# A change to a kernel

A Trainium2 kernel in Tile. Each change is traced through the code before it is run; then its result is given, and at the end why.

## The kernel

This version passes the check below. Parts that the changes do not touch are left out, as marked.

~~~python
from contextlib import ExitStack, nullcontext
import concourse.bass as bass
import concourse.tile as tile
from concourse import mybir
from concourse._compat import with_exitstack
from concourse.masks import make_identity
FP = mybir.dt.float32
BF = mybir.dt.bfloat16
I32 = mybir.dt.int32
AF = mybir.ActivationFunctionType
ALU = mybir.AluOpType
AX = mybir.AxisListType
PSUM = bass.MemoryType.PSUM
DRAM = bass.MemoryType.DRAM
P = 128
EPS = 1e-5
HC = 32
GT = 4
SB = 2
BASE = 0x40000000
SIGN = -0x80000000
# ... lines 22 to 31 stand in the diff
class Piece:
    def __init__(self, name, start, row, cap, first, second):
        self.name, self.start, self.row, self.n = name, start, row, row * P
        self.cap, self.first, self.second = cap, first, second
# ... lines 36 to 61 left out
):
    nc = tc.nc
    N, D = x.shape
    E = src.shape[0]
    H = gw1.shape[1]
    NX = rw2.shape[1]
    FH = ew1.shape[2]
    CB = D // P
    assert D == 2 * P and H == P and FH == D and rw1.shape[1] == P
    W = D + 2
    NTILE = -(-N // P)
    NGRP = -(-NTILE // GT)
    NBLK = -(-NTILE // SB)
    TROWS = -(-(N + P) // P) * P
    BN = SB * P
    assert N < 1 << LOW
    cold = [Piece("a", 98304, 256, 12, 7, 4), Piece("c", 131072, 512, 23, 12, 9)]
    hot = [Piece("b", 0, 512, 23, 23, 0), Piece("e", 65536, 256, 12, 12, 0)]
# ... lines 80 to 83 left out
    HOT = 12
    READ = [range(0, 6), range(5, HOT)]
    NTHR = NBLK - 1
    def hot_range(blk, i, d):
        p = hot[i]
        per = min(BN, N - blk * BN) / N
        def bound(k, sign):
            at = min(max(E * (P * k / N) ** 0.5 - p.start, 0.0), p.n) * per
            return at + sign * 5 * at**0.5
# ... lines 93 to 98 stand in the diff
        for g in range(NGRP):
            t0 = g * GT
            nt = min(GT, NTILE - t0)
            rows = min(GT * P, N - t0 * P)
            if rows % P:
                assert nt == 1, "the rows that don't fill a tile make a group of their own"
            yield g, t0, nt, rows, min(P, rows)
    const = ctx.enter_context(tc.tile_pool(name="const", bufs=1))
    dram = ctx.enter_context(tc.tile_pool(name="dram", bufs=1, space=DRAM))
    y_rows = dram.tile([N, TERMS * W], BF, name="y_rows")
# ... lines 109 to 114 stand in the diff
    nc.vector.memset(dn, 0.0)
    ident = const.tile([P, P], FP, name="ident")
    make_identity(nc, ident)
    eps_t = const.tile([P, 1], FP, name="eps_t")
    nc.vector.memset(eps_t, EPS)
    ones = const.tile([P, P], FP, name="ones")
    nc.vector.memset(ones, 1.0)
    count = const.tile([P, BN], BF, name="count")
    nc.gpsimd.iota(count, pattern=[[1, BN]], base=0, channel_multiplier=0, allow_small_or_imprecise_dtypes=True)
    thr = const.tile([P, NTHR], FP, name="thr")
    nc.gpsimd.iota(thr, pattern=[[-BN, NTHR]], base=-BN, channel_multiplier=0, allow_small_or_imprecise_dtypes=True)
    nc.vector.tensor_scalar(thr, thr, 0.5, None, op0=ALU.add)
    first_d = const.tile([P, HOT], FP, name="first_d")
    nc.gpsimd.iota(first_d, pattern=[[P, HOT]], base=0, channel_multiplier=0, allow_small_or_imprecise_dtypes=True)
    def column(ap, n, name):
        t = const.tile([P, n], FP, name=name)
# ... lines 131 to 138 stand in the diff
    p_t = ctx.enter_context(tc.tile_pool(name="e_pt", bufs=1, space=PSUM))
    sps = tc.tile_pool(name="s_ps", bufs=2, space=PSUM)
    sq_ps = sps.__enter__()
    wn = ctx.enter_context(tc.tile_pool(name="e_w", bufs=3))
    gp = ctx.enter_context(tc.tile_pool(name="e_g", bufs=GBUF))
    hp1 = ctx.enter_context(tc.tile_pool(name="e_h", bufs=5))
    csp = ctx.enter_context(tc.tile_pool(name="e_c", bufs=HELD))
    srt = tc.tile_pool(name="srt", bufs=1)
    sp_small = srt.__enter__()
    row_i = sp_small.tile([P, 1], I32, name="row_i")
    nc.gpsimd.iota(row_i, pattern=[[0, 1]], base=0, channel_multiplier=1)
# ... lines 150 to 220 left out
    def turned(p, k, name):
        o = pool_of(p).tile([P, p.row], FP, name=f"{name}_{p.name}", bufs=2)
        for c0 in range(0, p.row, 4 * P):
            n = min(4 * P, p.row - c0)
            ps = sq_ps.tile([P, 4 * P], FP, name="turn")
# ... lines 226 to 269 left out
    starts = const.tile([P, len(pieces), NBLK], I32, name="starts")
    nc.vector.memset(starts, 0)
    def starts_of(i0):
        i1, n = i0 + 1, 1
        ps = sq_ps.tile([P, 4 * P], FP, name="turn")
        pc = ps[:, : n * NTHR]
        nc.tensor.matmul(pc, ones, cnts[:, i0:i1], start=True, stop=True)
        for i in range(i0, i1):
            nc.vector.tensor_scalar(
# ... lines 279 to 285 stand in the diff
    nc.scalar.dma_start(gw2_t, gw2)
# ... lines 287 to 294 stand in the diff
    nw = n_work.__enter__()
    groups = list(node_groups())
    def x_load(g):
        if g >= len(groups):
            return None
        _, t0, nt, rows, r = groups[g]
        xs = nw.tile([P, GT, D], FP, name=f"xs{g % 2}", bufs=2)
        nc.sync.dma_start(xs[:r, :nt], x[t0 * P : t0 * P + rows].rearrange("(t p) d -> p t d", p=r))
        return xs
    few = [nw.tile([P, NFEW], I32, name=nm) for nm in ("src_c", "dst_c")]
# ... lines 305 to 312 left out
    before = const.tile([P, P], BF, name="before")
    other = const.tile([P, 1], FP, name="other")
    nc.gpsimd.iota(other, pattern=[[0, 1]], base=N, channel_multiplier=1, allow_small_or_imprecise_dtypes=True)
    nc.gpsimd.iota(before, pattern=[[1, P]], base=0, channel_multiplier=-1, allow_small_or_imprecise_dtypes=True)
    nc.vector.tensor_scalar(before, before, 0.0, None, op0=ALU.is_lt)
    zero = nw.tile([P, W], FP, name="zero")
    nc.vector.memset(zero, 0.0)
    def other_loads():
# ... lines 321 to 323 left out
        for t, ap in zip(few, (src, dst)):
            nc.sync.dma_start(t[:, :whole], ap[FEW : FEW + whole * P].rearrange("(p t) -> p t", t=whole))
            if E > FEW + whole * P:
                rest = E - FEW - whole * P
                nc.sync.dma_start(t[:rest, whole:], ap[FEW + whole * P :].rearrange("(p t) -> p t", t=1))
        for t in range(TROWS // P):
            nc.sync.dma_start(table[t * P : (t + 1) * P], zero)
            yield 0, 1000
    rstd_n = nw.tile([P, NTILE], FP, name="rstd_n")
    shift_n = nw.tile([P, NTILE], FP, name="shift_n")
    def deviations():
        mv = nw.tile([P, NTILE, 2], FP, name="mv")
        nc.vector.memset(mv[:, NTILE - 1], 1.0)
        xs = [x_load(g) for g in range(4)]
        for g, t0, nt, rows, r in groups:
            for j in range(nt):
                st = nw.tile([P, 6], FP, name="st", bufs=2)
                nc.vector.bn_stats(st[:r], xs[g][:r, j])
                nc.vector.bn_aggr(mv[:r, t0 + j], st[:r])
                yield 500, 0
            xs.append(x_load(g + 4))
        nc.scalar.activation(rstd_n, mv[:, :, 1], AF.Sqrt, bias=eps_t)
        yield 0, 2500
# ... lines 347 to 354 stand in the diff
    for h in range(P // HC):
        nc.vector.memset(one_head[h * HC : (h + 1) * HC, h * HC : (h + 1) * HC], 1.0)
        nc.vector.memset(head_of[h * HC : (h + 1) * HC, h : h + 1], 1.0)
    nc.vector.scalar_tensor_tensor(centre, one_head, -1.0 / HC, ident, op0=ALU.mult, op1=ALU.add)
# ... lines 359 to 383 left out
    def few_edges():
        got = {}
        def gather(i):
            if i < NFEW:
                r = min(P, E - FEW - i * P)
                gt = gp.tile([P, TERMS, W], BF, name="gt")
                nc.gpsimd.indirect_dma_start(
                    out=gt[:r].rearrange("p k w -> p (k w)"),
                    out_offset=None,
                    in_=y_rows,
                    in_offset=bass.IndirectOffsetOnAxis(ap=few[1][:r, i : i + 1], axis=0),
                )
                got[i] = r, gt
        gather(0)
        gather(1)
        for i in range(NFEW):
# ... lines 400 to 402 left out
            ps = p_t.tile([P, GT * P], FP, name="pT")
# ... lines 404 to 409 left out
            nc.gpsimd.indirect_dma_start(
                out=table,
                out_offset=bass.IndirectOffsetOnAxis(ap=few_row[:r, i : i + 1], axis=0),
                in_=sm[:r],
                in_offset=None,
# ... lines 415 to 418 left out
        for g, t0, nt, rows, r in groups[line::2]:
# ... lines 420 to 477 left out
        def __init__(self, steps, before=()):
            self.steps, self.before, self.due, self.open = steps, before, 0.0, True
    clock = [0.0]
    def run(lines, until=None):
        while True:
# ... lines 483 to 490 left out
            try:
                busy, wait = next(a.steps)
                clock[0] += busy
                a.due = clock[0] + wait
# ... lines 495 to 507 left out
        def load(g):
            if g < len(groups):
                _, t0, nt, rows, r = groups[g]
                xts[g] = hw.tile([P, GT, CB, P], FP, name="xt", bufs=3)
                nc.sync.dma_start(xts[g][:, :nt, :, :r], xnT_d[t0 : t0 + nt, :, :, :r].rearrange("t p c n -> p t c n"))
        load(0)
        yield 0, 3000
        for g, t0, nt, rows, r in groups:
# ... lines 516 to 544 left out
        for g, t0, nt, rows, r in groups:
# ... lines 546 to 578 left out
            s_row = p_t.tile([P, GT * P], FP, name="pT")
# ... lines 580 to 622 left out
        line_d.due = 12000.0
        line_l.due = 16000.0
        for a in line_u[1:]:
            a.before = lines_y
        line_t.before = line_u[0].before = [line_l]
        first_lines = [line_l, line_d] + lines_y + [line_a, line_u[0], line_t]
        while any(a.open for a in first_lines):
# ... lines 630 to 643 left out
        pT = p_t.tile([P, GT * P], FP, name="pT")
# ... lines 645 to 659 left out
    for i, (blk, ps) in enumerate(passes):
# ... lines 661 to 669 left out
    for at, (i, half, j, _, _) in enumerate(steps_c):
# ... lines 671 to 676 left out
    class Cold:
        def __init__(self, sorted_to):
            self.made, self.done, self.loaded, self.sorted_to = 0, 0, 0, sorted_to
            self.wt, self.keys, self.gts, self.hot = {}, {}, {}, {}
            self.sums, self.parts = {}, {}
            self.load(0)
            self.load(1)
        def load(self, i):
            while self.loaded <= min(i, len(passes) - 1):
                blk, ps = passes[self.loaded]
                for p in ps:
                    self.sorted_to(p)
                self.wt[self.loaded] = window_load(blk, ps, "a")
                self.loaded += 1
# ... lines 691 to 696 left out
        def make(self):
# ... lines 698 to 704 left out
            if (i, j) not in self.gts:
                gt = gp.tile([P, TERMS, W], BF, name="gt")
                nc.gpsimd.indirect_dma_start(
# ... lines 708 to 710 left out
                    in_offset=bass.IndirectOffsetOnAxis(ap=dsts[:, j : j + 1], axis=0),
# ... lines 712 to 727 left out
        def step(self):
# ... lines 729 to 738 left out
            if stop:
                blk, ps = passes[i]
# ... lines 741 to 755 left out
    with tc.manual_schedule(engines=ORDERED):
# ... lines 757 to 761 left out
        due = clock[0]
        while line_c.open:
            cold_edges.step()
            clock[0] += 200.0
            due = max(due + 2200.0, clock[0])
            run(beside, due)
    n_work.__exit__(None, None, None)
    wp = ctx.enter_context(tc.tile_pool(name="x_w", bufs=1, side="right"))
    rw1_t = wp.tile([P, CB, P], FP, name="rw1_t")
    nc.scalar.dma_start(rw1_t, rw1.rearrange("(c p) h -> p c h", p=P))
    rw2_t = wp.tile([P, NX], FP, name="rw2_t")
    nc.scalar.dma_start(rw2_t, rw2)
    rb1_t = column(rb1, 1, "rb1_t")
# ... lines 775 to 780 stand in the diff
    for i in range(3):
        ew_t.append(wp.tile([P, NX, CB, D], FP, name=f"ew{i}_t"))
    def expert_loads():
        for e in range(NX):
# ... lines 785 to 790 stand in the diff
    )
    up = ctx.enter_context(tc.tile_pool(name="x_u", bufs=2, side="right"))
    def node_load(nt, r, x_rows, xnT_rows):
        u = up.tile([P, GT, D], FP, name="u")
        nc.sync.dma_start(u[:r, :nt], x_rows.rearrange("(t p) d -> p t d", p=r))
# ... lines 796 to 801 stand in the diff
        _, t0, nt, rows, r = groups[g]
        nodes[g] = node_load(nt, r, x[t0 * P : t0 * P + rows], xnT_d[t0 : t0 + nt])
    line_w = Line(expert_loads())
    beside = [line_w, line_u[1], line_q, line_h, line_a2, line_u[2], line_b, line_u[3], line_b2, line_e]
    with tc.manual_schedule(engines=ORDERED):
        load(0)
        while any(a.open for a in beside):
            cold_edges.step()
            clock[0] += 200.0
            due = max(due + 1300.0, clock[0])
# ... lines 812 to 818 left out
    wk = ctx.enter_context(tc.tile_pool(name="x_work", bufs=2, side="right"))
    hp = ctx.enter_context(tc.tile_pool(name="x_h", bufs=2, side="right"))
    p_x = ctx.enter_context(tc.tile_pool(name="x_ps", bufs=3, space=PSUM))
    p_h = ctx.enter_context(tc.tile_pool(name="h_ps", bufs=2, space=PSUM))
    def bank():
        return p_x.tile([P, GT * P], FP, name="px")
    def bank_h():
        return p_h.tile([P, GT * P], FP, name="ph")
    F32NS, BFNS = 1.67, 112.0
    hot_wt = {}
    def hot_counts(blk):
# ... lines 830 to 840 left out
        nc.vector.tensor_scalar(rd, keys, 8, (1 << BLK - 8) - 1, op0=ALU.logical_shift_right, op1=ALU.bitwise_and)
        rdls, c0 = [], 0
        for p, ds in zip(hot, READ):
            rdl = op1.tile([P, len(ds), p.cap], FP, name=f"rdl_{p.name}")
            nc.vector.tensor_tensor(
                rdl,
                rd[:, None, c0 : c0 + p.cap].to_broadcast([P, len(ds), p.cap]),
                first_d[:, ds[0] : ds[-1] + 1, None].to_broadcast([P, len(ds), p.cap]),
                op=ALU.subtract,
            )
# ... lines 851 to 857 stand in the diff
        ends = {d: (min(a for a, t in enumerate(todo) if t[0] == d), max(a for a, t in enumerate(todo) if t[0] == d)) for d in range(HOT)}
        targets, reads = {}, []
        for a, (d, i, j) in enumerate(todo):
            while len(reads) < min(len(todo), a + 5):
                d1, i1, j1 = todo[len(reads)]
                k = 1
                while k < 4 and len(reads) + k < len(todo) and todo[len(reads) + k] == (d1, i1, j1 + k):
                    k += 1
                rdl, c0 = rdls[i1]
                fr = ohp.tile([P, 4, P], BF, name="fr")
# ... lines 868 to 895 left out
    def hot_sums(blk, u):
        tiles = range(blk * SB, min(NTILE, (blk + 1) * SB))
# ... lines 898 to 900 left out
        cn = yield from hot_counts(blk)
# ... lines 902 to 919 left out
    def add_sums(u, cs, t, r):
        nc.vector.tensor_scalar(dn[:r, t, :], cs[:r, D:], 1e-12, None, op0=ALU.max)
        den = wk.tile([P, 1], FP, name="den")
        nc.vector.reciprocal(den[:r], dn[:r, t, 0:1])
        nc.vector.scalar_tensor_tensor(u[:r], cs[:r, :D], den[:r], u[:r], op0=ALU.mult, op1=ALU.add)
    def node_terms(u, xT, nt, r):
        for j in range(nt):
            pm = bank_h()
            for c in range(CB):
                nc.tensor.matmul(
                    pm[:r, c * P : (c + 1) * P], xT[:, j, c, :r], kv[:, c, :], start=True, stop=True
# ... lines 931 to 937 stand in the diff
            nc.vector.bn_stats(st[:r], u[:r, j, :])
            nc.vector.bn_aggr(mv[:r, j, :], st[:r])
            yield 300
        rstd = wk.tile([P, GT], FP, name="rstd")
        nc.scalar.activation(rstd[:r, :nt], mv[:r, :nt, 1], AF.Sqrt, bias=eps_t[:r])
        nc.vector.reciprocal(rstd[:r, :nt], rstd[:r, :nt])
        f = wk.tile([P, GT, D], FP, name="f", bufs=1)
        for j in range(nt):
            nc.vector.tensor_scalar(
                f[:r, j, :], u[:r, j, :], mv[:r, j, 0:1], rstd[:r, j : j + 1], op0=ALU.subtract, op1=ALU.mult
# ... lines 948 to 954 stand in the diff
                nc.tensor.transpose(pT[:, j * P : j * P + r], f[:r, j, c * P : (c + 1) * P], ident[:r, :r])
            nc.scalar.copy(fT[:, c, :rows], pT[:, :rows])
            yield 1500
        ph = bank()
        for c in range(CB):
            nc.tensor.matmul(ph[:, :rows], rw1_t[:, c, :], fT[:, c, :rows], start=(c == 0), stop=(c == CB - 1))
        rh = wk.tile([P, GT * P], FP, name="rh", bufs=1)
        nc.scalar.activation(rh[:, :rows], ph[:, :rows], AF.Relu, bias=rb1_t)
        yield 3000
        pl = bank()[:, : GT * NX].rearrange("p (t e) -> p t e", e=NX)
        for j in range(nt):
            nc.tensor.matmul(pl[:r, j, :], rh[:, j * P : j * P + r], rw2_t, start=True, stop=True)
        def small(name):
            return wk.tile([P, GT, NX], FP, name=name)[:r, :nt]
        def one(name):
            return wk.tile([P, GT], FP, name=name)[:r, :nt]
        def over(a):
            return a[:, :, None].to_broadcast([r, nt, NX])
        def over_t(a):
            return a[:r, None, :].to_broadcast([r, nt, NX])
        lg = small("lg")
        nc.vector.tensor_tensor(lg, pl[:r, :nt], over_t(rb2_t), op=ALU.add)
        mx = one("mx")
        nc.vector.tensor_reduce(mx, lg, axis=AX.X, op=ALU.max)
        nc.vector.tensor_tensor(lg, lg, over(mx), op=ALU.subtract)
        pr = small("pr")
        nc.scalar.activation(pr, lg, AF.Exp)
        se = one("se")
        nc.vector.tensor_reduce(se, pr, axis=AX.X, op=ALU.add)
        nc.vector.reciprocal(se, se)
# ... lines 985 to 994 stand in the diff
            nc.vector.tensor_reduce(at, hot_e, axis=AX.X, op=ALU.max)
            nc.vector.tensor_tensor(hot_e, hot_e, over(at), op=ALU.is_equal)
            if i == 0:
                nc.vector.scalar_tensor_tensor(pr, hot_e, -4.0, pr, op0=ALU.mult, op1=ALU.add)
            tops.append(top)
            hots.append(hot_e)
            yield 1000
# ... lines 1002 to 1092 stand in the diff
                    yield None
                u, xT = nodes[g]
                yield from node_terms(u, xT, nt, r)
                self.terms = g
                self.next_load()
                for blk in range(t0 // SB, -(-(t0 + nt) // SB)):
# ... lines 1099 to 1128 stand in the diff
            for i in (first, 1 - first):
                took = next(lines[i], None)
                if took is not None:
                    if i == first:
                        self.time[i] += took[1]
                    self.spend(took[0])
# ... lines 1135 to 1141 stand in the diff
        credit = 0.0
        while cold_edges.done < len(steps_c):
            if cold_edges.held() < HELD - 2:
                cold_edges.step()
                work.now += TERMS * BFNS
# ... lines 1147 to 1159 stand in the diff
    found = wk.tile([P, 1], FP, name="found")
    nc.vector.tensor_reduce(found, dn[:, :, 1], axis=AX.X, op=ALU.add)
    total = bank()
    nc.tensor.matmul(total[:, 0:1], ones, found, start=True, stop=True)
    nc.vector.tensor_scalar(worst[:, 6:7], total[:, 0:1], float(E), None, op0=ALU.not_equal)
    any_here = wk.tile([P, 1], FP, name="any_here")
    nc.vector.tensor_reduce(any_here, worst, axis=AX.X, op=ALU.max)
    nc.tensor.matmul(total[:, 1:2], ones, any_here, start=True, stop=True)
    any_bad = wk.tile([P, 1], FP, name="any_bad")
    nc.vector.tensor_scalar(any_bad, total[:, 1:2], 1.0, None, op0=ALU.min)
    nc.vector.tensor_copy(bad, any_bad)
    def edges_again(e0, r):
# ... lines 1172 to 1190 left out
        nc.gpsimd.indirect_dma_start(
            out=gt[:r].rearrange("p k w -> p (k w)"),
            out_offset=None,
            in_=y_rows,
            in_offset=bass.IndirectOffsetOnAxis(ap=d_i[:r], axis=0),
        )
        ps = bank()
# ... lines 1198 to 1201 left out
        nc.gpsimd.indirect_dma_start(
            out=table,
            out_offset=bass.IndirectOffsetOnAxis(ap=row[:r], axis=0),
            in_=sm[:r],
            in_offset=None,
            compute_op=ALU.add,
        )
    def nodes_again(t, r):
        u, xT = node_load(1, r, x[bass.ds(t * P, r)], xnT_d[bass.ds(t, 1)])
        for _ in node_terms(u, xT, 1, r):
            pass
        cs = csp.tile([P, W], FP, name="cs")
        nc.sync.dma_start(cs[:r], table[bass.ds(t * P, r)])
        add_sums(u[:, 0], cs, 0, r)
# ... lines 1216 to 1222 stand in the diff
        nc.vector.memset(zero, 0.0)
        for t in range(TROWS // P):
            nc.sync.dma_start(table[t * P : (t + 1) * P], zero)
# ... lines 1226 to 1256 left out
_OUTS = [((6250, 256), "float32")]
def kernel(**inputs):
# ... lines 1259 to 1265 left out
    for name in _INS:
        a = _np.ascontiguousarray(inputs[name])
        arrays[f"in_{name}_dram"] = a
        args.append(nc.dram_tensor(f"in_{name}_dram", a.shape, _mybir.dt.from_np(a.dtype), kind="ExternalInput").ap())
    for i, (shape, dtype) in enumerate(_OUTS):
        dt = _mybir.dt.from_np(_np.dtype(dtype))
        args.append(nc.dram_tensor(f"out_{i}_dram", shape, dt, kind="ExternalOutput").ap())
# ... lines 1273 to 1275 left out
    got = tuple(r.results[0][f"out_{i}_dram"] for i in range(len(_OUTS)))
    return got[0]
~~~

## The check

Each version is built for the chip and then run in the instruction-level simulator with its race detector on. The run must end, and the outputs must be finite and agree with the reference within bounds. A version can fail by a data race, a semaphore race, a deadlock, NaN or inf, wrong values, a read of memory that it has not written, or a refusal by the build. The simulator fills memory that was never written with NaN and refuses most reads of bytes that still belong to an earlier tile. Tile gives a tile its slot at its first write; tiles of one tag take their slots in the order in which the code first writes them, while other ready work may be reordered; a deadlock over slots is found when the kernel is built. The race detector takes semaphore waits and drains, with what follows from them, as order. Queue order serves between TensorE's matmuls and transposes, except in the row-tile case below; on another engine it does not order a compute instruction's write after an earlier compute instruction's read, whatever the distance. It also counts as data races, when nothing orders them, two engines on one PSUM bank and 32-partition quadrant, reads included; two matmuls from different row tiles of one tiling mode into one bank and quadrant; and two Pool instructions in which different Q7 cores both read or both write the same 16 partitions, the cores being counted from each operand's start partition. A wait on an engine's compute instruction covers its earlier compute instructions. Most reads of SBUF or PSUM bytes last written under another tensor's name are refused, padding included.

## Change 1, to the kernel above

~~~diff
--- before.py
+++ after.py
@@ -22,10 +22,10 @@
 LOW = 13
 TERMS = 3
 HB = 12
-GBUF = 19
+GBUF = 16
 AHEAD = 10
-HELD = 14
-LEAD = 5
+HELD = 13
+LEAD = 4
 LAST = 150000.0
 def signed(bits):
     return bits - (1 << 32) if bits >= 1 << 31 else bits
@@ -93,6 +93,9 @@
         lo = 0 if d == READ[i][0] else int(bound(d, -1) // P)
         hi = p.cap if d == READ[i][-1] else -int(-bound(d + 1, 1) // P)
         return max(0, lo), min(p.cap, hi)
+    CHUNKS = [range(0, 6), range(6, NGRP - 2)]
+    DENSE = range(NGRP - 2, NGRP)
+    SLOT = 2 * P
     def rows_of(t):
         return min(P, N - t * P)
     def node_groups():
@@ -109,6 +112,8 @@
     table = dram.tile([TROWS, W], FP, name="table")
     xnT_d = dram.tile([NTILE, P, CB, P], FP, name="xnT_d")
     lists = {p.name: dram.tile([p.n + p.cap * P], FP, name=f"list_{p.name}") for p in pieces}
+    u_d = dram.tile([NTILE, P, D], FP, name="u_d")
+    f_d = dram.tile([NTILE, P, D], FP, name="f_d")
     yh = const.tile([P, HB, TERMS, W], BF, name="yh")
     kv = const.tile([P, CB, P], FP, name="kv")
     dn = const.tile([P, NTILE, 2], FP, name="dn")
@@ -131,8 +136,8 @@
         with nc.allow_non_contiguous_dma(reason="a vector over partitions"):
             nc.scalar.dma_start(t, ap.rearrange("(n p) -> p n", p=P))
         return t
-    def spread(ap, n, name):
-        t = const.tile([P, n], FP, name=name)
+    def spread(ap, n, name, pool=const):
+        t = pool.tile([P, n], FP, name=name)
         nc.scalar.dma_start(t, bass.AP(tensor=ap.tensor, offset=ap.offset, ap=[[0, P], [1, n]]))
         return t
     p_u = ctx.enter_context(tc.tile_pool(name="e_pu", bufs=2, space=PSUM))
@@ -279,7 +284,7 @@
                 starts[:, i, 1:], pc[:, (i - i0) * NTHR : (i - i0 + 1) * NTHR], -0.5, 0.5 * pieces[i].n,
                 op0=ALU.mult, op1=ALU.add,
             )
-    gw1_t = const.tile([P, CB, H], FP, name="gw1_t")
+    gw1_t = sp_small.tile([P, CB, H], FP, name="gw1_t")
     nc.scalar.dma_start(gw1_t, gw1.rearrange("(c p) h -> p c h", p=P))
     gb1_t = column(gb1, 1, "gb1_t")
     gw2_t = const.tile([P, 1], FP, name="gw2_t")
@@ -287,8 +292,8 @@
     gb2_t = spread(gb2, 1, "gb2_t")
     klw_t = column(klw.rearrange("h o c -> (h o c)"), CB, "klw_t")
     klb_t = column(klb.rearrange("h o c -> (h o c)"), CB, "klb_t")
-    vlw_t = spread(vlw, D, "vlw_t")
-    vlb_t = spread(vlb, D, "vlb_t")
+    vlw_t = spread(vlw, D, "vlw_t", sp_small)
+    vlb_t = spread(vlb, D, "vlb_t", sp_small)
     n_ps = tc.tile_pool(name="n_ps", bufs=1, space=PSUM)
     p_n = n_ps.__enter__()
     n_work = tc.tile_pool(name="n_work", bufs=1, side="right")
@@ -347,8 +352,8 @@
         nc.vector.reciprocal(rstd_n, rstd_n)
         nc.vector.scalar_tensor_tensor(shift_n, mv[:, :, 0], -1.0, rstd_n, op0=ALU.mult, op1=ALU.mult)
         yield 600, 500
-    one_head = const.tile([P, P], FP, name="one_head")
-    centre = const.tile([P, P], FP, name="centre")
+    one_head = sp_small.tile([P, P], FP, name="one_head")
+    centre = sp_small.tile([P, P], FP, name="centre")
     head_of = const.tile([P, P // HC], FP, name="head_of")
     nc.vector.memset(one_head, 0.0)
     nc.vector.memset(head_of, 0.0)
@@ -775,6 +780,11 @@
     rb2_t = spread(rb2, NX, "rb2_t")
     eb1_t = column(eb1.rearrange("e h -> (e h)"), NX * CB, "eb1_t")
     eb2_t = column(eb2.rearrange("e h -> (e h)"), NX * CB, "eb2_t")
+    eb_rows = []
+    for i, ap in enumerate((eb1, eb2)):
+        t = wp.tile([NX, D], FP, name=f"eb{i}_rows")
+        nc.scalar.dma_start(t, ap)
+        eb_rows.append(t)
     eb3_t = wp.tile([NX, D], FP, name="eb3_t")
     nc.scalar.dma_start(eb3_t, eb3)
     ew_t = []
@@ -785,6 +795,13 @@
             for t, w in zip(ew_t, (ew1, ew2, ew3)):
                 nc.sync.dma_start(t[:, e], w[e].rearrange("(c p) h -> p c h", p=P))
                 yield 0, 4000
+    tri = wp.tile([P, P], BF, name="tri")
+    nc.gpsimd.iota(tri, pattern=[[1, P]], base=0, channel_multiplier=-1, allow_small_or_imprecise_dtypes=True)
+    nc.vector.tensor_scalar(tri, tri, 0.0, None, op0=ALU.is_gt)
+    ones_b = wp.tile([P, P], BF, name="ones_b")
+    nc.vector.memset(ones_b, 1.0)
+    number = wp.tile([P, 1], FP, name="number")
+    nc.gpsimd.iota(number, pattern=[[0, 1]], base=0, channel_multiplier=1, allow_small_or_imprecise_dtypes=True)
     last_first = wp.tile([P, NX], FP, name="last_first")
     nc.gpsimd.iota(
         last_first, pattern=[[-1, NX]], base=NX, channel_multiplier=0, allow_small_or_imprecise_dtypes=True
@@ -796,6 +813,25 @@
         xT = up.tile([P, GT, CB, P], FP, name="xT", bufs=1)
         nc.sync.dma_start(xT[:, :nt, :, :r], xnT_rows[:, :, :, :r].rearrange("t p c n -> p t c n"))
         return u, xT
+    class Chunk:
+        def __init__(self, i, gs):
+            self.groups = gs
+            self.t0, self.n = groups[gs[0]][1], sum(groups[g][2] for g in gs)
+            assert all(groups[g][4] == P for g in gs)
+            self.tiles = (2 * self.n * P + NX * (SLOT - 1)) // SLOT
+            self.rows = dram.tile([self.tiles * SLOT, D], FP, name=f"slot_rows{i}")
+            self.made = dram.tile([self.tiles * SLOT, D], FP, name=f"slot_made{i}")
+            self.hots = wp.tile([P, self.n, 2, NX], FP, name=f"hots{i}")
+            self.weight = wp.tile([P, self.n, 2], FP, name=f"weight{i}")
+            self.place = wp.tile([P, self.n, 2], FP, name=f"place{i}")
+            self.pos = wp.tile([P, self.n, 2], I32, name=f"pos{i}")
+            self.sums = wp.tile([P, self.n + 1, NX], FP, name=f"sums{i}")
+            self.expert = wp.tile([P, self.tiles], I32, name=f"expert{i}")
+            self.bias = wp.tile([P, 2 * CB, self.tiles], FP, name=f"bias{i}")
+    chunks = [Chunk(i, gs) for i, gs in enumerate(CHUNKS)]
+    chunk_of = {g: c for c in chunks for g in c.groups}
+    for c in chunks:
+        nc.vector.memset(c.sums[:, 0], 0.0)
     nodes, kept = {}, {}
     last_group = len(groups) - 1
     def load(g):
@@ -851,7 +887,7 @@
             rdls.append((rdl, c0))
             c0 += p.cap
         yield 0, 0
-        cn = op1.tile([P, HOT, BN], BF, name="cn")
+        cn = op1.tile([P, HOT, BN], BF, name="cn", bufs=1)
         todo = [
             (d, i, j) for d in range(HOT) for i, ds in enumerate(READ) if d in ds for j in range(*hot_range(blk, i, d))
         ]
@@ -931,7 +967,7 @@
                 )
             nc.vector.tensor_tensor(u[:r, j, :], pm[:r, :D], u[:r, j, :], op=ALU.add)
             yield 2 * P * F32NS, 2 * P * F32NS
-    def before_experts(u, nt, rows, r, kept):
+    def before_experts(u, nt, rows, r, kept, chunk=None, t0=0):
         mv = wk.tile([P, GT, 2], FP, name="mv")
         for j in range(nt):
             st = wk.tile([P, 6], FP, name="st")
@@ -948,7 +984,9 @@
             )
             yield 200
         yield 3000
-        fT = wk.tile([P, CB, GT * P], FP, name="fT")
+        if chunk is not None:
+            nc.sync.dma_start(f_d[t0 : t0 + nt].rearrange("t p d -> p t d"), f[:r, :nt])
+        fT = wk.tile([P, CB, nt * P], FP, name=f"fT{nt}", bufs=1)
         for c in range(CB):
             pT = bank()
             for j in range(nt):
@@ -985,10 +1023,11 @@
         nc.vector.tensor_tensor(pr, pr, over(se), op=ALU.mult)
         yield 1000
         tops, hots = [], []
+        q0 = 0 if chunk is None else t0 - chunk.t0
         for i in range(2):
             top = one(f"top{i}")
             nc.vector.tensor_reduce(top, pr, axis=AX.X, op=ALU.max)
-            hot_e = small(f"hot{i}")
+            hot_e = small(f"hot{i}") if chunk is None else chunk.hots[:, q0 : q0 + nt, i, :]
             nc.vector.tensor_tensor(hot_e, pr, over(top), op=ALU.is_equal)
             nc.vector.tensor_tensor(hot_e, hot_e, over_t(last_first), op=ALU.mult)
             at = one(f"at{i}")
@@ -1002,91 +1041,252 @@
         e2 = one("e2")
         nc.vector.tensor_tensor(e2, tops[1], tops[0], op=ALU.subtract)
         nc.scalar.activation(e2, e2, AF.Exp)
-        g1 = one("g1")
+        g1 = one("g1") if chunk is None else chunk.weight[:, q0 : q0 + nt, 0]
+        g2 = e2 if chunk is None else chunk.weight[:, q0 : q0 + nt, 1]
         nc.vector.tensor_scalar(g1, e2, 1.0, None, op0=ALU.add)
         nc.vector.reciprocal(g1, g1)
-        nc.vector.tensor_tensor(e2, e2, g1, op=ALU.mult)
+        nc.vector.tensor_tensor(g2, e2, g1, op=ALU.mult)
         gate = wk.tile([P, GT, NX], FP, name="gate")
-        gr = gate[:r, :nt]
+        gr, g_2 = gate[:r, :nt], small("gate2")
         nc.vector.tensor_tensor(gr, hots[0], over(g1), op=ALU.mult)
-        nc.vector.tensor_tensor(hots[1], hots[1], over(e2), op=ALU.mult)
-        nc.vector.tensor_tensor(gr, gr, hots[1], op=ALU.add)
-        kept += [fT, gate]
+        nc.vector.tensor_tensor(g_2, hots[1], over(g2), op=ALU.mult)
+        nc.vector.tensor_tensor(gr, gr, g_2, op=ALU.add)
+        if chunk is not None:
+            both = wk.tile([P, GT, NX], BF, name="both")
+            nc.vector.tensor_tensor(both[:, :nt], hots[0], hots[1], op=ALU.add)
         yield 3000
-    def experts(u, nt, rows, r, kept, into, started=lambda: None):
-        fT, gate = kept
         pT = bank()
         for j in range(nt):
             nc.tensor.transpose(pT[:NX, j * P : j * P + r], gate[:r, j, :], ident[:r, :r])
         gT = wk.tile([NX, GT * P], FP, name="gT", bufs=1)
         nc.scalar.copy(gT[:, :rows], pT[:NX, :rows])
-        yield 1000
-        acc = wk.tile([P, GT, D], FP, name="acc")
-        def pair(j0):
-            return bank().rearrange("p (t d) -> p t d", d=D), range(j0, min(nt, j0 + 2))
+        if chunk is not None:
+            ps = bank()
+            some = both[:, :nt].rearrange("p t e -> p (t e)")
+            nc.tensor.matmul(ps[:, : nt * NX], tri, some, start=True, stop=True)
+            nc.tensor.matmul(ps[:, GT * NX : (GT + nt) * NX], ones_b, some, start=True, stop=True)
+        yield 2000
+        if chunk is not None:
+            for j in range(nt):
+                nc.vector.tensor_tensor(
+                    chunk.sums[:, q0 + j + 1], chunk.sums[:, q0 + j], ps[:, (GT + j) * NX : (GT + j + 1) * NX], op=ALU.add
+                )
+            rank = small("rank")
+            nc.vector.tensor_tensor(
+                rank, ps[:, : nt * NX].rearrange("p (t e) -> p t e", e=NX), chunk.sums[:, q0 : q0 + nt], op=ALU.add
+            )
+            for i in range(2):
+                at = small("at_e")
+                nc.vector.tensor_tensor(at, hots[i], rank, op=ALU.mult)
+                nc.vector.tensor_reduce(chunk.place[:, q0 : q0 + nt, i], at, axis=AX.X, op=ALU.add)
         for j0 in range(0, nt, 2):
-            po, js = pair(j0)
-            for j in js:
+            po = bank().rearrange("p (t d) -> p t d", d=D)
+            for j in range(j0, min(nt, j0 + 2)):
                 nc.tensor.matmul(po[:r, j - j0], gT[:, j * P : j * P + r], eb3_t, start=True, stop=True)
-            for j in js:
-                nc.vector.tensor_tensor(acc[:r, j, :], po[:r, j - j0], u[:r, j, :], op=ALU.add)
-            yield len(js) * D * F32NS
-        started()
-        def layer(name, w, bias, e, ins):
-            h = hp.tile([P, CB, GT * P], FP, name=name)
-            made[name, e] = h
+            for j in range(j0, min(nt, j0 + 2)):
+                nc.vector.tensor_tensor(u[:r, j, :], po[:r, j - j0], u[:r, j, :], op=ALU.add)
+            yield 1500
+        if chunk is None:
+            kept += [fT, gate]
+        else:
+            nc.sync.dma_start(u_d[t0 : t0 + nt].rearrange("t p d -> p t d"), u[:r, :nt])
+            yield 1000
+    MOST = max(c.n for c in chunks)
+    def route(c):
+        q = wk.tile([P, NX], I32, name="q", bufs=1)
+        nc.vector.tensor_scalar(q, c.sums[:, c.n], float(SLOT - 1), None, op0=ALU.add)
+        nc.vector.tensor_scalar(q, q, 8, None, op0=ALU.logical_shift_right)
+        before_e = wk.tile([P, NX + 1], FP, name="before_e", bufs=1)
+        nc.vector.memset(before_e[:, 0:1], 0.0)
+        for e in range(NX):
+            nc.vector.tensor_tensor(before_e[:, e + 1 : e + 2], before_e[:, e : e + 1], q[:, e : e + 1], op=ALU.add)
+        own = wk.tile([P, 2 * MOST, NX], FP, name="own", bufs=1)[:, : 2 * c.n]
+        nc.vector.tensor_tensor(
+            own, c.hots.rearrange("p t i e -> p (t i) e"), before_e[:, None, :NX].to_broadcast([P, 2 * c.n, NX]), op=ALU.mult
+        )
+        at = wk.tile([P, 2 * c.n], FP, name=f"first_at{c.t0}", bufs=1)
+        nc.vector.tensor_reduce(at, own, axis=AX.X, op=ALU.add)
+        nc.vector.scalar_tensor_tensor(
+            at, at, float(SLOT), c.place.rearrange("p t i -> p (t i)"), op0=ALU.mult, op1=ALU.add
+        )
+        nc.vector.tensor_scalar(
+            c.pos.rearrange("p t i -> p (t i)"), at, float(c.tiles * SLOT - 1), 0.0, op0=ALU.min, op1=ALU.max
+        )
+        past = wk.tile([P, 2 * MOST, NX], FP, name="own", bufs=1)[:, : c.tiles, : NX - 1]
+        nc.vector.tensor_tensor(
+            past,
+            count[:, : c.tiles, None].to_broadcast([P, c.tiles, NX - 1]),
+            before_e[:, None, 1:NX].to_broadcast([P, c.tiles, NX - 1]),
+            op=ALU.is_ge,
+        )
+        of = wk.tile([P, c.tiles], FP, name=f"of{c.t0}", bufs=1)
+        nc.vector.tensor_reduce(of, past, axis=AX.X, op=ALU.add)
+        nc.vector.tensor_copy(c.expert, of)
+        hot_t = wk.tile([NX, c.tiles], FP, name=f"hot_t{c.t0}", bufs=1)
+        nc.vector.tensor_scalar(hot_t, of[:NX], number[:NX], None, op0=ALU.is_equal)
+        yield 4000
+        ps = bank()
+        for i in range(2):
             for f in range(CB):
-                ph = bank()
-                for c in range(CB):
-                    nc.tensor.matmul(
-                        ph[:, :rows],
-                        w[:, e, c, f * P : (f + 1) * P],
-                        ins[:, c, :rows],
-                        start=(c == 0),
-                        stop=(c == CB - 1),
+                a = (i * CB + f) * c.tiles
+                nc.tensor.matmul(
+                    ps[:, a : a + c.tiles], eb_rows[i][:, f * P : (f + 1) * P], hot_t, start=True, stop=True
+                )
+        nc.scalar.copy(c.bias.rearrange("p l t -> p (l t)"), ps[:, : 2 * CB * c.tiles])
+        yield 500
+        fs = {}
+        def load(j):
+            if j < c.n:
+                fs[j] = wk.tile([P, D], FP, name="f_again", bufs=4)
+                nc.sync.dma_start(fs[j], f_d[c.t0 + j])
+        load(0)
+        load(1)
+        for j in range(c.n):
+            load(j + 2)
+            for i in range(2):
+                nc.gpsimd.indirect_dma_start(
+                    out=c.rows,
+                    out_offset=bass.IndirectOffsetOnAxis(ap=c.pos[:, j, i : i + 1], axis=0),
+                    in_=fs[j],
+                    in_offset=None,
+                )
+                yield 2500
+        yield 6000
+    def layer(w, ins, n, bias):
+        ph = bank().rearrange("p (c n) -> p c n", n=SLOT)
+        for f in range(CB):
+            for c in range(CB):
+                nc.tensor.matmul(
+                    ph[:, f, :n], w[:, c, f * P : (f + 1) * P], ins[:, c, :n], start=(c == 0), stop=(c == CB - 1)
+                )
+                yield n * F32NS
+        h = hp.tile([P, CB, SLOT], FP, name="h", bufs=3)
+        for f in range(CB):
+            nc.scalar.activation(h[:, f, :n], ph[:, f, :n], AF.Relu, bias=bias(f))
+        return h
+    def last(w, h2, k, r):
+        po = bank().rearrange("p (t d) -> p t d", d=D)
+        for j in range(k):
+            for c in range(CB):
+                nc.tensor.matmul(
+                    po[:r, j], h2[:, c, j * P : j * P + r], w[:, c, :], start=(c == 0), stop=(c == CB - 1)
+                )
+            yield CB * D * F32NS
+        return po
+    def slots(c):
+        rows, turned_in, first_h, second_h, which, own_w = {}, {}, {}, {}, {}, {}
+        def load(i):
+            if i < c.tiles:
+                rows[i] = hp.tile([P, 2, D], FP, name="rows")
+                nc.sync.dma_start(rows[i], c.rows[i * SLOT : (i + 1) * SLOT].rearrange("(j p) d -> p j d", p=P))
+        def weights(i, k):
+            if 0 <= i < c.tiles:
+                own_w[i, k] = hp.tile([P, CB, D], FP, name=f"w{k}", bufs=1)
+                nc.scalar.copy(own_w[i, k][:, None], ew_t[k][:, bass.ds(which[i], 1)])
+        load(0)
+        for i in range(c.tiles + 3):
+            if i < c.tiles:
+                load(i + 1)
+                a = rows.pop(i)
+                pT = bank().rearrange("p (c n) -> p c n", n=SLOT)
+                for j in range(2):
+                    for k in range(CB):
+                        nc.tensor.transpose(pT[:, k, j * P : (j + 1) * P], a[:, j, k * P : (k + 1) * P], ident)
+                    yield 2 * P * F32NS
+                turned_in[i] = hp.tile([P, CB, SLOT], FP, name="turned_in")
+                nc.scalar.copy(turned_in[i], pT)
+                which[i] = nc.scalar.value_load(c.expert[0:1, i : i + 1], min_val=0, max_val=NX - 1)
+            if 0 <= i - 1 < c.tiles:
+                a = i - 1
+                first_h[a] = yield from layer(own_w.pop((a, 0)), turned_in.pop(a), SLOT, lambda f: c.bias[:, f, a : a + 1])
+            weights(i, 0)
+            if 0 <= i - 2 < c.tiles:
+                b = i - 2
+                second_h[b] = yield from layer(
+                    own_w.pop((b, 1)), first_h.pop(b), SLOT, lambda f: c.bias[:, CB + f, b : b + 1]
+                )
+            weights(i - 1, 1)
+            if 0 <= i - 3 < c.tiles:
+                b = i - 3
+                po = yield from last(own_w.pop((b, 2)), second_h.pop(b), 2, P)
+                y = hp.tile([P, 2, D], FP, name="y")
+                nc.scalar.copy(y, po)
+                nc.sync.dma_start(c.made[b * SLOT : (b + 1) * SLOT].rearrange("(j p) d -> p j d", p=P), y)
+            weights(i - 2, 2)
+    def combined(c):
+        yield 6000
+        got, us = {}, {}
+        def gather(a):
+            if a < 2 * c.n:
+                got[a] = hp.tile([P, D], FP, name="got", bufs=4)
+                nc.gpsimd.indirect_dma_start(
+                    out=got[a],
+                    out_offset=None,
+                    in_=c.made,
+                    in_offset=bass.IndirectOffsetOnAxis(ap=c.pos[:, a // 2, a % 2 : a % 2 + 1], axis=0),
+                )
+        def load(j):
+            if j < c.n:
+                us[j] = hp.tile([P, D], FP, name="us", bufs=4)
+                nc.sync.dma_start(us[j], u_d[c.t0 + j])
+        load(0)
+        load(1)
+        for a in range(3):
+            gather(a)
+            yield 2500
+        for j in range(c.n):
+            load(j + 2)
+            u = us.pop(j)
+            for i in range(2):
+                gather(2 * j + i + 3)
+                nc.vector.scalar_tensor_tensor(
+                    u, got.pop(2 * j + i), c.weight[:, j, i : i + 1], u, op0=ALU.mult, op1=ALU.add
+                )
+                yield 2500
+            a = (c.t0 + j) * P
+            nc.sync.dma_start(out[a : a + P], u)
+    def experts(u, nt, r, kept, into):
+        fT, gate = kept
+        todo = [(j, min(2, nt - j), e) for j in range(0, nt, 2) for e in range(NX)]
+        first_h, second_h = {}, {}
+        for i in range(len(todo) + 2):
+            if i < len(todo):
+                j, k, e = todo[i]
+                n = (k - 1) * P + r
+                first_h[i] = yield from layer(
+                    ew_t[0][:, e], fT[:, :, j * P : j * P + n], n, lambda f: eb1_t[:, e * CB + f : e * CB + f + 1]
+                )
+            if 0 <= i - 1 < len(todo):
+                j, k, e1 = todo[i - 1]
+                second_h[i - 1] = yield from layer(
+                    ew_t[1][:, e1], first_h.pop(i - 1), (k - 1) * P + r, lambda f: eb2_t[:, e1 * CB + f : e1 * CB + f + 1]
+                )
+            if i >= 2:
+                j, k, e2 = todo[i - 2]
+                po = yield from last(ew_t[2][:, e2], second_h.pop(i - 2), k, r)
+                for a in range(k):
+                    nc.vector.scalar_tensor_tensor(
+                        u[:r, j + a], po[:r, a], gate[:r, j + a, e2 : e2 + 1], u[:r, j + a], op0=ALU.mult, op1=ALU.add
                     )
-                    yield rows * F32NS
-                bc = bias[:, e * CB + f : e * CB + f + 1]
-                nc.scalar.activation(h[:, f, :rows], ph[:, :rows], AF.Relu, bias=bc)
-        def last(e):
-            h2 = made.pop(("h2", e))
-            for j0 in range(0, nt, 2):
-                po, js = pair(j0)
-                for j in js:
-                    for c in range(CB):
-                        nc.tensor.matmul(
-                            po[:r, j - j0],
-                            h2[:, c, j * P : j * P + r],
-                            ew_t[2][:, e, c, :],
-                            start=(c == 0),
-                            stop=(c == CB - 1),
-                        )
-                    yield CB * D * F32NS
-                for j in js:
-                    nc.vector.scalar_tensor_tensor(
-                        acc[:r, j, :], po[:r, j - j0], gate[:r, j, e : e + 1], acc[:r, j, :], op0=ALU.mult, op1=ALU.add
-                    )
-        made = {}
-        for i in range(NX + 2):
-            if i < NX:
-                yield from layer("h1", ew_t[0], eb1_t, i, fT)
-            if 1 <= i <= NX:
-                yield from layer("h2", ew_t[1], eb2_t, i - 1, made.pop(("h1", i - 1)))
-            if i >= 2:
-                yield from last(i - 2)
-        nc.sync.dma_start(into.rearrange("(t p) d -> p t d", p=r), acc[:r, :nt])
+        nc.sync.dma_start(into.rearrange("(t p) d -> p t d", p=r), u[:r, :nt])
     class Work:
         def __init__(self):
-            self.now, self.due, self.left = 0.0, 0.0, ALL
-            self.sums, self.late, self.chain = self.to_sums(), self.to_experts(), []
-            self.terms, self.ready, self.begun, self.ended = -1, -1, -1, -1
+            self.now, self.left = 0.0, ALL
+            self.sums, self.late = self.to_sums(), self.to_experts()
+            self.chains = [([], [0.0]), ([], [0.0])]
+            self.terms, self.free, self.ready, self.open = -1, -1, set(), True
             self.time, self.landed = [0.0, 0.0], 0.0
             hot_wt[0] = window_load(0, hot, "b")
         def next_load(self):
             g = max(nodes) + 1
-            if g <= last_group and self.terms >= g - 1 and self.begun >= g - 2:
+            if g <= last_group and self.terms >= g - 1 and self.free >= g - 2:
                 load(g)
                 self.landed = self.now + 10000.0
+        def to_chain(self, i, steps):
+            q, due = self.chains[i]
+            if not q:
+                due[0] = self.now
+            q.append(steps)
         def to_sums(self):
             for g, (_, t0, nt, rows, r) in enumerate(groups):
                 while g not in nodes or self.now < self.landed:
@@ -1099,30 +1299,43 @@
                     while min(NTILE, (blk + 1) * SB) - 1 not in cold_edges.sums:
                         yield None
                     yield from hot_sums(blk, u)
-                while self.ended < g - 2:
+                self.to_chain(0, self.to_ready(g))
+        def to_ready(self, g):
+            _, t0, nt, rows, r = groups[g]
+            c = chunk_of.get(g)
+            kept[g] = []
+            yield from before_experts(nodes[g][0], nt, rows, r, kept[g], c, t0)
+            if c is None:
+                self.ready.add(g)
+                return
+            self.free = g
+            self.next_load()
+            if g == c.groups[-1]:
+                yield from route(c)
+                self.ready.add(c)
+        def to_experts(self):
+            for c in chunks:
+                while c not in self.ready:
                     yield None
-                kept[g] = []
-                self.chain.append((g, before_experts(u, nt, rows, r, kept[g])))
-        def to_experts(self):
-            for g, (_, t0, nt, rows, r) in enumerate(groups):
-                while self.ready < g:
+                for took in slots(c):
+                    yield took, took * SHARE
+                self.to_chain(1, combined(c))
+            for g in DENSE:
+                while g not in self.ready:
                     yield None
-                def begun():
-                    self.begun = g
-                    self.next_load()
-                for took in experts(nodes[g][0], nt, rows, r, kept.pop(g), out[t0 * P : t0 * P + rows], begun):
+                _, t0, nt, rows, r = groups[g]
+                for took in experts(nodes[g][0], nt, r, kept.pop(g), out[t0 * P : t0 * P + rows]):
                     yield took, took * SHARE
-                self.ended = g
+            self.open = False
         def spend(self, took):
             self.now += took
             self.left -= took
-            while self.chain and self.now >= self.due:
-                g, steps = self.chain[0]
-                try:
-                    self.due = self.now + next(steps)
-                except StopIteration:
-                    self.chain.pop(0)
-                    self.ready = g
+            for q, due in self.chains:
+                while q and self.now >= due[0]:
+                    try:
+                        due[0] = self.now + next(q[0])
+                    except StopIteration:
+                        q.pop(0)
         def step(self):
             lines = [self.sums, self.late]
             first = int(self.time[1] < self.time[0])
@@ -1135,7 +1348,11 @@
                     return took[0]
             self.time = [0.0, 0.0]
             return None
-    ALL = 1.1 * NTILE / GT * (64 * GT * P * F32NS + 2 * (70 * BFNS + 2 * HOT * TERMS * BFNS) + GT * 2 * P * F32NS)
+    ALL = F32NS * (
+        NTILE * 2 * P
+        + sum(c.tiles for c in chunks) * (4 * P + 12 * SLOT)
+        + sum(groups[g][2] for g in DENSE) * NX * (8 * P + 2 * D)
+    ) + NBLK * BFNS * (76 + 2 * HOT * TERMS)
     SHARE = 0.8
     with tc.manual_schedule(engines=ORDERED):
         work = Work()
@@ -1147,13 +1364,14 @@
                 credit += max(0.0, (work.left - LAST) / (len(steps_c) - cold_edges.done + 1))
             else:
                 credit = max(credit, 1000.0)
+                work.spend(100.0)
             while credit > 0:
                 took = work.step()
                 if took is None:
                     credit = 0.0
                     break
                 credit -= took
-        while work.ended < last_group:
+        while work.open or any(q for q, _ in work.chains):
             if work.step() is None:
                 work.spend(500.0)
     bad = const.tile([P, 1], I32, name="bad")
@@ -1216,7 +1434,7 @@
         parts = []
         for _ in before_experts(u, 1, r, r, parts):
             pass
-        for _ in experts(u, 1, r, r, parts, out[bass.ds(t * P, r)]):
+        for _ in experts(u, 1, r, parts, out[bass.ds(t * P, r)]):
             pass
     with tc.If(nc.values_load(bad[0:1, 0:1], min_val=0, max_val=1) > 0):
         zero = csp.tile([P, W], FP, name="cs")
~~~

### Trace

1. Hunks in order.
- Constants: `GBUF` 16, `HELD` 13, `LEAD` 4; smaller `gp` and `csp`.
- `CHUNKS`, `DENSE`, `SLOT` = 256.
- DRAM tiles `u_d`, `f_d`.
- `spread` takes a pool; `gw1_t`, `vlw_t`, `vlb_t`, `one_head`, `centre` move to `sp_small`.
- `eb_rows`, `tri`, `ones_b`, `number` in `wp`.
- `Chunk`: DRAM `slot_rows{i}`, `slot_made{i}`; SBUF `hots`, `weight`, `place`, `pos`, `sums`, `expert`, `bias`.
- `cn` gets `bufs=1`.
- `before_experts`: stores `f_d` and `u_d`, ranks, adds the `eb3` term; `fT{nt}` has `bufs=1`.
- New `route`, `layer`, `last`, `slots`, `combined`; `experts` rewritten; tags `h`, `rows`, `w{k}`, `turned_in`, `y`, `got`, `us` in `hp`; banks `px`.
- `Work`: two chains, `free`, `open`; `ALL`, extra `spend`, loop end, call in `nodes_again`.

2. Sizes. N = 6250, NTILE = 49, NGRP = 13. Group 12 has nt = 1, rows = 6250 − 6144 = 106. `CHUNKS` = groups 0..5 and 6..10; `DENSE` = 11, 12. NX is not printed. It is `rw2.shape[1]`, here 6. Chunk 0: n = 24, tiles = (6144 + 1530)//256 = 29. Chunk 1: n = 20, tiles = (5120 + 1530)//256 = 25. All chunk groups have r = 128, so the assert holds.

3. Ranks. `tri[p, j]` = (j − p > 0), so the matmul counts earlier partitions in the same tile. `ones_b` gives tile totals. Both matmuls go to one bank with `start=True`, at columns 0:24 and 24:48. The second clears bits, not data, and nothing accumulates afterwards. `rank` = in-tile count + `sums[:, q0+j]`, with `sums[:, 0]` set by memset. The `-4.0` step makes `hots[1]` differ from `hots[0]`, so `both` holds only 0 and 1. Each vector instruction has one PSUM input. Places are unique per expert.

4. `route` arithmetic. `q` = (count + 255) >> 8, `before_e` is the prefix sum, `pos` = 256·before + place. The sum of `q` is at most (6144 + 6·255)/256 < 30, so `pos` < 7424 and the clamp never merges two indices. The add of `before_e` (fp32) and `q` (int32) is converted per operand, and the values are small. The second `own` tile is sliced `[:, :29, :5]` of `[P, 48, 6]`, written after `at` reads the first; it fits. The bias matmuls use 4·29 = 116 columns of one bank, K = 6, with both operands starting at partition 0.

5. Who writes `c.rows`? The only printed writer is `indirect_dma_start(out=c.rows, out_offset=...c.pos[:, j, i : i + 1]...)`, run 2·n times with 128 rows each. Chunk 0 gets 48·128 = 6144 rows written out of 29·256 = 7424, leaving 1280 unwritten. Chunk 1 gets 5120 of 6400, again leaving 1280. No zero fill of `c.rows` appears, unlike `table`, which gets `nc.sync.dma_start(table[t * P : (t + 1) * P], zero)`. `Chunk` is new and printed whole, so unchanged left-out lines cannot name it.

6. Who reads it? `slots` loads whole tiles: `nc.sync.dma_start(rows[i], c.rows[i * SLOT : (i + 1) * SLOT]...)` for i = 0..28. With about 1024 rows per expert, each expert's last tile is, as a rule, part empty. For example, a count of 770 gives q = 4, and tile 3 holds 2 written rows and 254 unwritten. The count in step 5 makes such a read certain for any routing. The simulator fills those bytes with NaN. The DRAM tile has its own name and the DMA only copies, so NaN enters `rows[i]`.

7. Where does the NaN go? `nc.tensor.transpose(pT[:, k, j*P:(j+1)*P], a[:, j, k*P:(k+1)*P], ident)` turns each row into a column. The Trainium skill, "TensorE: Matmul & The Clock Gate", describes the transpose as a matmul in transpose mode with identity as the other operand. It does not say whether NaN crosses between rows in that mode. If it acts as a product over the 128 rows, NaN·0 spoils valid columns too. If it acts as a move, NaN stays in its column. In either case `nc.scalar.copy(turned_in[i], pT)` carries NaN, and `layer` feeds it to the matmul and `Relu`. `layer` contracts over features, so columns stay apart. `last` gives one output partition per slot, and `c.made` receives NaN in the empty rows. `combined` gathers only at `c.pos`. Under a pure move, `out` stays finite, but NaN has passed through TensorE and ScalarE on the way.

8. Legality of new operands. `nc.scalar.value_load(c.expert[0:1, i:i+1], ...)` loads a register on ScalarE, and ScalarE uses it in `nc.scalar.copy(own_w[i, k][:, None], ew_t[k][:, bass.ds(which[i], 1)])`. The dynamic slice is on a free dim and the partition stays dim 0. `of` ≤ 5, since `past` has 5 columns, which matches `max_val`. There are 54 value loads in total, each live for three trips; whether registers suffice is builder behaviour. GpSimd touches no PSUM.

9. Slots. Tag `h` has 3 bufs. At trip i, `first_h[i-1]` is written while `first_h[i-2]` and `second_h[i-3]` are live, which makes 3. Then `second_h[i-2]` is written with `first_h[i-2]` as its input, `first_h[i-1]` awaiting trip i+1, and `second_h[i-3]` awaiting `last` later in trip i. Yet `first_h[i-2]` is read only by this layer's matmuls, which precede the allocation's first write (the activation), so its slot frees in time. `experts` has the same pattern. `w{k}` has 1 buf, and `weights(i, 0)` follows the layer that reads `w0` of i−1. `got` has 4 bufs: `gather(2j+i+3)` writes while three others are live, filling all 4. `f_again` and `us` keep 3 of 4 live. `fT4` and `fT1` are separate tags, so groups 11 and 12 can both be held; `gate` has 2 bufs for them. `px` has 3 banks, shared by two lines; a bank held across a `yield` is released by instructions emitted later on ordered engines. The interleaving depends on left-out scheduling lines, so a slot deadlock stays open.

10. Loading. `free >= g - 2` for g = 12 needs `free` = 10, which `to_ready(10)` sets before `next_load()`. Group 12 takes the `u` slot of group 10, already stored to `u_d`. This closes.

11. Moved constants and space. The last reads of `gw1_t`, `centre` and the others, and the exit of `srt`, are left out. For SBUF, `hp` grows from 16 KiB to about 6 + 4 + 6 + 4 + 4 + 4 + 4 = 32 KiB, while `gp`, `csp`, `acc`, `fT` and `cn` shrink; the total cannot be formed.

12. DMA order. Tile orders `f_d` store → load, the scatters to `c.rows` → loads, and `c.made` stores → gathers through tile dependencies. The scatter indices are disjoint. `out` tiles 0..43 come from `combined`, and 44..48 from `experts`.

13. Weighing. A build refusal (space, registers) or a slot deadlock would come first, but neither follows from the printed lines. The read of 1280 never-written rows of `slot_rows0` at `rows[i]` is certain on every schedule. The DMA copies NaN fill, and the transpose, copy and matmuls then consume it. The open question is whether the run stops at the read itself or at the first NaN in compute; a pass needs NaN to stay in its columns and be tolerated. The check lists a read of unwritten memory as a failure, and the read comes before any NaN arithmetic. The forecast is failure at that load.

Verdict before the run: it reads memory that it has not written, or goes out of bounds (chance of passing: 25 in 100).

### Result

The version produced NaN or inf.

~~~text
NonfiniteError: slot_rows0_4143 has 57344 nan elements, 87.5%
~~~

## Trying a fix

Steps 5 and 6 found it. For `slot_rows0`, 57344 elements at 87.5% describe one load of 65536: 224 of 256 rows, each 256 wide, unwritten. The repair must give every row of `c.rows` finite bytes before the scatters, in both chunks.

~~~diff
--- before.py
+++ after.py
@@ -1135,4 +1135,9 @@
         nc.scalar.copy(c.bias.rearrange("p l t -> p (l t)"), ps[:, : 2 * CB * c.tiles])
         yield 500
+        blank = wk.tile([P, D], FP, name="f_again", bufs=4)
+        nc.vector.memset(blank, 0.0)
+        for j in range(2 * c.tiles):
+            nc.sync.dma_start(c.rows[j * P : (j + 1) * P], blank)
+        yield 20000
         fs = {}
         def load(j):
~~~

The 58 and 50 stores cover 7424 and 6400 rows, and the scatters, traced later on the same DRAM tiles, wait for them. Padding stays zero or becomes finite through the biases, and no gather reads it. `blank` borrows a slot of `f_again`, so no space is added; its fourth buffer returns once the stores have read it. The build already got past slots and registers. A race or wrong values later in the slot path remain the main risk. Chance of passing: 80 in 100.

The patched version passed the check.

The pass confirms the fill: each row of both `c.rows` tensors is written before `slots` loads it, which cures the fault; the patched version was not run on a chip. The scatters change only rows already zeroed, and WAW order between fill and scatter is needed. The stores and `yield 20000` sit inside `route`, before its scatters. `c.made` needs no fill, since `y` covers its tiles whole.

## Why change 1 failed

The deciding rule comes from the check: memory never written is NaN. Before the change `experts` read `fT` in SBUF, just copied over the columns used, and `table`, the buffer filled by scatter, was zeroed first.

On a chip the empty rows would hold stale bytes. `layer` and `last` keep the slots apart, and `combined` gathers only at `c.pos`. Whether a NaN row would spread through `nc.tensor.transpose` there is unsettled.

The trace in hindsight. The real cause was reached. Steps 5 and 6 decided it, and step 13 placed the stop at that load; it expected a failure for unwritten memory, which the simulator reported as NaN.

Steps 6, 7 and 13 let the DMA carry the NaN into `rows[i]` and on to the transpose and matmuls. The message names the DRAM source, so the run stopped before that.

Steps 9 and 11 rested on left-out lines. The failing run, which had got past the build, already settled registers, space and slot deadlock for that version, and the pass settles them for the patched version. The pass does not settle step 7's transpose question, because no NaN reaches the transpose any more.

To carry over. When a change scatters rows into a padded DRAM buffer and later loads it in whole tiles, count the rows written against the rows loaded and look for a fill of the padding before the first load.
